# A change to a kernel

A Trainium2 kernel in raw Bass. Each change is traced through the code before it is run; then its result is given, and at the end why.

## The inputs

From the reference program:

~~~python
kernel_name = 'mk_seq_postln_d2_jaxref_r8_2f73bf'
~~~

The reference program's inputs, by name, type and shape:

~~~text
L0_attn_x: float32 [4, 1024, 128]
L0_attn_w_qkv: float32 [128, 384]
L0_attn_b_qkv: float32 [384]
L0_attn_w_proj: float32 [128, 128]
L0_attn_b_proj: float32 [128]
L0_ffn_Wr: float32 [128, 8]
L0_ffn_br: float32 [8]
L0_ffn_W1: float32 [8, 128, 512]
L0_ffn_b1: float32 [8, 512]
L0_ffn_W2: float32 [8, 512, 128]
L0_ffn_b2: float32 [8, 128]
L1_attn_Wq: float32 [128, 128]
L1_attn_bq: float32 [128]
L1_attn_Wk: float32 [128, 128]
L1_attn_bk: float32 [128]
L1_attn_Wv: float32 [128, 128]
L1_attn_bv: float32 [128]
L1_attn_Wo: float32 [128, 128]
L1_attn_bo: float32 [128]
L1_ffn_router_w: float32 [32, 128]
L1_ffn_router_bias: float32 [32]
L1_ffn_gate_w: float32 [32, 128, 128]
L1_ffn_up_w: float32 [32, 128, 128]
L1_ffn_down_w: float32 [32, 128, 128]
L1_ffn_sgate_w: float32 [512, 128]
L1_ffn_sup_w: float32 [512, 128]
L1_ffn_sdown_w: float32 [128, 512]
~~~

## The kernel

This version passes the check below. Parts that the changes do not touch are left out, as marked.

~~~python
import numpy as np
from collections import deque, namedtuple
from contextlib import ExitStack
import concourse.bass as bass
from concourse import mybir
fp32 = mybir.dt.float32
bf16 = mybir.dt.bfloat16
i32 = mybir.dt.int32
u32 = mybir.dt.uint32
ALU = mybir.AluOpType
ACT = mybir.ActivationFunctionType
AX = mybir.AxisListType
P = 128
BATCH, SEQ, C = 4, 1024, 128
N = BATCH * SEQ
TILES = N // P
TB = SEQ // P
HALF = 512
HEADS, HD = 16, 8
EPS = 1e-5
STEPS_A = 4
E0, H0, K0 = 8, 512, 2
# ... lines 23 to 30 left out
GH = 4
# ... lines 32 to 42 left out
class Order:
    def __init__(self, engine, sem, base=0):
        self.engine, self.sem, self.base, self.count = engine, sem, base, 0
    def done(self, instruction):
        self.count += 1
        instruction.then_inc(self.sem, 1)
        self.engine.wait_ge(self.sem, self.base + self.count)
class Later:
    def __init__(self, engine, sem, count=0):
        self.engine, self.sem, self.count = engine, sem, count
    def mark(self, instruction):
        self.count += 1
        instruction.then_inc(self.sem, 1)
    def ready(self):
        self.engine.wait_ge(self.sem, self.count)
# ... lines 58 to 63 left out
def wait_past(engine, sem, count):
    if not isinstance(count, int) or count > 0:
        engine.wait_ge(sem, count)
AHEAD, AHEAD1 = 2, 2
class Spaced:
    def __init__(self, pool, landed):
        self.pool, self.landed, self.count = pool, landed, 0
    def start(self, **transfer):
        lap, u = divmod(self.count, len(self.landed))
# ... lines 73 to 75 left out
        self.count += 1
def wait_landed(engine, landed, count):
    ahead = len(landed)
    for u in range(ahead):
        if count > u:
            engine.wait_ge(landed[u], (count + ahead - 1 - u) // ahead * 16)
# ... lines 82 to 92 left out
def stage_setup(nc, G, I):
    with ExitStack() as ctx:
        M = Mem(nc, ctx)
        filled, shaped = M.sem("filled"), M.sem("shaped")
        G.spent = M.sems
        with nc.Block() as block:
            @block.gpsimd
            def _(pool):
                pool.memset(G.ident[:], 0.0).then_inc(filled, 1)
# ... lines 102 to 117 left out
                pool.affine_select(out=G.ident[:], in_=G.ident[:], compare_op=ALU.not_equal, fill=1.0,
# ... lines 119 to 122 left out
def emit_clear(engine, dst, value, cleared):
    rows, width = dst.shape
    each = rows // P
    return engine.dma_start(dst.rearrange("(p s) c -> p s c", s=each),
                            value[:, None, :].to_broadcast([P, each, width])).then_inc(cleared, 16)
# ... lines 128 to 149 left out
def stage_linear_attention(nc, G, I, R):
    NORMED = 0
    KV = 2 * C
    OUT = C + HEADS
    PER_BANK = HALF // OUT
    with ExitStack() as ctx:
# ... lines 156 to 185 left out
        B = G.bank
# ... lines 187 to 195 left out
        with nc.Block() as block:
            @block.sync
            def _(sp):
# ... lines 199 to 207 left out
                for b in range(BATCH):
                    sp.dma_start(G.x_rows[:, b * TB:(b + 1) * TB, :],
# ... lines 210 to 213 left out
                def keep(i):
                    sp.wait_ge(norm_done, i + 1)
                    sp.dma_start(G.x_rows[:, tiles(i), :], x_new[:]).then_inc(x_kept, 16)
# ... lines 217 to 226 left out
            def _(pe):
# ... lines 228 to 253 left out
                def turn(rows, psum_done):
                    for t in range(TB):
                        mm = pe.transpose(B[TURNED[t // 4]][:, (t % 4) * P:(t % 4 + 1) * P], rows[:, t, :], G.ident[:])
# ... lines 257 to 305 left out
            def _(act):
# ... lines 307 to 343 left out
            def _(pool):
# ... lines 345 to 347 left out
                for i in range(BATCH):
                    pool.tensor_tensor(G.x_rows[:, tiles(i), :], G.x_rows[:, tiles(i), :],
                                       bproj[:, None, :].to_broadcast([P, TB, C]), ALU.add).then_inc(xb_done, 1)
                @repeat(pool, BATCH)
                def _(i):
# ... lines 353 to 357 left out
            def _(dve):
# ... lines 359 to 394 left out
                def early_choice():
# ... lines 396 to 398 left out
                    R.vec_count = order.count
                def back(i, before, more):
# ... lines 401 to 418 left out
                    for c in range(2):
                        dve.wait_ge(y_done, i * 2 + c + 1)
                        dve.tensor_tensor(y[:, 4 * c:4 * c + 4, :], B[1 + c][:].rearrange("p (t n) -> p t n", t=4),
                                          G.x_rows[:, bass.ds(i * TB + 4 * c, 4), :], ALU.add).then_inc(y_taken, 1)
# ... lines 423 to 439 left out
                    assert order.count == STEPS_A
# ... lines 441 to 448 left out
        self.E, self.K, self.G = experts, chosen, G
# ... lines 450 to 525 left out
def stage_route0(nc, G, I, R, W, S):
    BITS = 30
    with ExitStack() as ctx:
# ... lines 529 to 534 left out
        count, tried, spread = M.sb("count", [P, 3], bf16), M.sb("tried", [P, 3]), M.sb("spread", [P, E0])
# ... lines 536 to 543 left out
        row = M.sb("row_of", [P, K0, TILES])
        row_i, lane_i, slot_i = [M.sb(name, [P, K0, TILES], i32) for name in ("row_i", "lane_i", "slot_i")]
        lane, slot = M.sb("lane_of", [P, K0, TILES], bf16), M.sb("slot_of", [P, K0, TILES], bf16)
        in_slot = M.sb("in_slot", [P, K0, TILES, SLOT_TILES], bf16)
        in_lane = M.sb("in_lane", [P, K0, TILES, P], bf16)
        whose = M.sb("whose", [P, K0, TILES, 2, SLOT_TILES], bf16)
# ... lines 550 to 555 left out
        B = G.bank
        over = lambda v: v[:, None, :].to_broadcast([P, TILES, E0])
        with nc.Block() as block:
            @block.sync
            def _(sp):
# ... lines 561 to 570 left out
            def _(pool):
# ... lines 572 to 574 left out
                for k in range(K0):
# ... lines 576 to 579 left out
                for k in range(K0):
# ... lines 581 to 585 left out
            def _(act):
                emit_exp(act, R, 1)
                for k in range(K0):
# ... lines 589 to 591 left out
            def _(pe):
# ... lines 593 to 595 left out
                for c in range(2):
                    mm = pe.transpose(B[0][:, c * P:(c + 1) * P], flat[:, c * P:(c + 1) * P], G.ident[:])
                mm.then_inc(gateT_psum, 1)
                for i in range(BITS // 2):
                    pe.wait_ge(cnt_in, i + 1)
                    pe.matmul(B[1][:, 0:3], same_expert[:], count[:], start=True, stop=True).then_inc(cnt_out, 1)
# ... lines 602 to 608 left out
                for k in range(K0):
                    pe.wait_ge(by_tile, k + 1)
                    pe.wait_ge(by_lane, k + 1)
                    for half in range(HALVES):
                        pe.wait_ge(lanes_done, k * HALVES + half + 1)
                        for t in range(half * each, (half + 1) * each):
                            mm = pe.matmul(B[7][:, 0:2 * SLOT_TILES], in_lane[:, k, t, :],
                                           whose[:, k, t].rearrange("p x s -> p (x s)"),
                                           start=(k == 0 and t == 0), stop=(k == K0 - 1 and t == TILES - 1))
                mm.then_inc(owner_psum, 1)
            @block.vector
            def _(dve):
# ... lines 621 to 635 left out
                for i in range(BITS // 2):
                    for j in range(3):
                        last = dve.tensor_scalar(compared[:, j], gateT[:], tried[:, j:j + 1], None, ALU.is_ge, ALU.add,
                                                 accum_out=count[:, j:j + 1])
# ... lines 640 to 664 left out
                for k in range(K0):
# ... lines 666 to 672 left out
                for k in range(K0):
                    dve.tensor_tensor(in_slot[:, k], G.lane_b[:, None, 0:SLOT_TILES].to_broadcast([P, TILES, SLOT_TILES]),
                                      slot[:, k, :, None].to_broadcast([P, TILES, SLOT_TILES]), ALU.is_equal).then_inc(slots_done, 1)
                for k in range(K0):
# ... lines 677 to 702 left out
def stage_experts0(nc, G, I, S, W):
    HC = H0 // P
    ST = SLOTS0 // P
    FIRST = min(SLOTS0, HALF)
    PARTS = ((0, FIRST), (FIRST, SLOTS0))
    RING = 3
    with ExitStack() as ctx:
# ... lines 710 to 712 left out
        rows = [M.sb(f"rows_{v}", [P, ST, C]) for v in ring]
# ... lines 714 to 719 left out
        B = G.bank
        with nc.Block() as block:
            @block.gpsimd
            def _(pool):
                spaced = Spaced(pool, landed)
                for e in range(E0):
                    if e >= RING:
                        pool.wait_ge(xT_psum, e - RING + 1)
                    for s in range(ST):
                        spaced.start(out=rows[e % RING][:, s, :], out_offset=None, in_=G.x_dram,
# ... lines 730 to 732 left out
            def _(sp):
# ... lines 734 to 748 left out
            def _(pe):
                def turn(e):
# ... lines 751 to 753 left out
                    for s in range(ST):
                        c, at = divmod(s * P, HALF)
                        mm = pe.transpose(B[c][:, at:at + P], rows[e % RING][:, s, :], G.ident[:])
# ... lines 757 to 785 left out
            def _(act):
# ... lines 787 to 806 left out
            def _(dve):
# ... lines 808 to 818 left out
LOAD_PARTS = 4
def emit_combine_load(sp, b, got, here, expert_out, choices):
    rows, part = SEQ * choices, SEQ * choices // LOAD_PARTS
    for q in range(LOAD_PARTS):
        t = slice(q * TB // LOAD_PARTS, (q + 1) * TB // LOAD_PARTS)
        sp.dma_start(got[:, t].rearrange("p t k c -> p t (k c)"),
                     expert_out[bass.ds(b * rows + q * part, part), :]
# ... lines 826 to 828 left out
def max_units():
    units = []
    for qt in range(TB):
        for seg in range(qt // 4 + 1):
            width = min(HALF, (qt + 1) * P - seg * HALF)
            heads = max(1, min(GH, HALF // width))
            if qt == 0:
                heads = 2
            units += [(qt, seg, h, heads, width) for h in range(0, GH, heads)]
# ... lines 838 to 871 left out
        for side, operand in enumerate((G.qa[b], G.ka[b])):
# ... lines 873 to 880 left out
def emit_load_direct(sp, G, Q, which, part):
    heads = Q.parts[which][0:GH * HD, part, :]
    rows = (G.qa, G.ka)[which][0]
    for copy in range(3):
        first = (copy * 3 * HD + part) if which == 0 else (part * 3 * HD + copy)
        sp.dma_start(rows[first:first + 3 * HD - 2:3], heads).then_inc(G.here[0], 16)
# ... lines 887 to 903 left out
def step_plan():
    def flags(n):
        return n == 0, n + 1 < STEPS, n + 2 < STEPS
    count = lambda n: sum(map(len, schedule(*flags(n))))
    base = [len(MAX_UNITS) + EARLY]
    for n in range(STEPS):
        base.append(base[-1] + count(n))
# ... lines 911 to 918 left out
Finish = namedtuple("Finish", "turn_att proj moments scale each turn_new logits softmax exp choose count place pick scatter paced")
LATER = Finish(turn_att=(12, 13), proj=(15, 16), moments=(18, 24), scale=26, each=2, turn_new=(28, 30), logits=32,
               softmax=(34, 35), exp=36, choose=(38, 45), count=45, place=(47, 49), pick=(50, 60), scatter=52, paced=4 * TB)
AT_ONCE = Finish(turn_att=(4, 5), proj=(7, 8), moments=(10, 12), scale=14, each=4, turn_new=(15, 16), logits=18,
                 softmax=(20, 20), exp=21, choose=(22, 27), count=27, place=(29, 30), pick=(31, 42), scatter=32, paced=12)
FINISH = {0: LATER, 1: LATER, 2: AT_ONCE}
QKV_UNITS = [("turn_x", 0), ("turn_x", 1), ("q", 0), ("k", 0), ("q", 1), ("k", 1), ("v", 0), ("v", 1)]
FINISH_UNITS = [("turn_att", 0), ("turn_att", 1), ("proj", 0), ("proj", 1), ("turn_new", 0), ("turn_new", 1),
                ("logits", 0), ("count", 0)]
# ... lines 928 to 930 left out
def side_units():
    at = {}
    for b in range(BATCH):
# ... lines 934 to 936 left out
        if b:
            f, base = FINISH[b - 1], b * BATCH_SLOTS
            for kind, slots in (("turn_att", f.turn_att), ("proj", f.proj), ("turn_new", f.turn_new),
                                ("logits", (f.logits,)), ("count", (f.count,))):
                for c, r in enumerate(slots):
                    assert base + r not in at
                    at[base + r] = kind, b - 1, c
    return at
SIDE_AT = side_units()
SIDE_ORDER = ([(kind, 0, c) for kind, c in QKV_UNITS] + [SIDE_AT[g] for g in sorted(SIDE_AT)]
              + [(kind, BATCH - 1, c) for kind, c in FINISH_UNITS])
SIDE_NO = {unit: n for n, unit in enumerate(SIDE_ORDER)}
def out_numbers():
    flags, base = step_plan()
    numbers = {}
    for n in range(1, STEPS):
        work = [what for slot in schedule(*flags(n)) for what in slot]
        numbers[n - 1] = base[n] + work.index(("out", -1, 0))
    return numbers
OUT_NO = out_numbers()
FIRST_UNITS, FIRST_BANKS = 6, 4
def in_second_bank(unit):
    kind, b, c = unit
    return b == BATCH - 1 and c == 1 and kind in ("turn_att", "proj", "turn_new")
SECOND_MOMENTS_AT = 26
class Chain:
    def __init__(self, M, G):
        self.G, self.bank = G, G.bank[7]
        self.w_q, self.w_k, self.w_v, self.w_o = [M.sb(f"w{x}_sb", [P, C]) for x in "qkvo"]
        self.b_q, self.b_k = M.sb("bq1_sb", [P, 1]), M.sb("bk1_sb", [P, 1])
        self.b_v, self.b_o = M.sb("bv1_sb", [P, C]), M.sb("bo_sb", [P, C])
        self.w_r, self.b_r = M.sb("wr1_sb", [P, E1]), M.sb("br1_sb", [P, E1])
        self.xT = M.sb("side_xT", [P, SEQ])
        self.stats, self.mv = M.sb("side_stats", [P, TB, 6]), M.sb("side_mv", [P, TB, 2])
        self.var_eps, self.less_mean, self.rstd, self.shift = [
            [M.sb(f"{name}_{x}", [P, TB]) for x in "qr"] for name in ("var_eps", "less_mean", "rstd", "shift")]
        self.att = [M.sb(f"att{u}", [P, TB, HEADS // GH, GH * HD]) for u in range(2)]
        self.attT = M.sb("attT_sb", [P, SEQ])
        self.logits, self.prob = M.sb("logits1", [P, TB, E1]), M.sb("prob1", [P, TB, E1])
        self.total = M.sb("total1", [P, TB])
        self.top, self.top_at = M.sb("top1", [P, TB, 8]), M.sb("top_at1", [P, TB, 8], u32)
        self.onehot = M.sb("onehot1", [P, K1, TB, E1], bf16)
        self.member, self.mask = M.sb("member1", [P, TB, E1], bf16), M.sb("mask1", [P, TB, E1], bf16)
        self.by_expert, self.scanned = M.sb("by_expert1", [P, E1, TB]), M.sb("scanned1", [P, E1, TB])
        self.goes_on = M.sb("goes_on1", [P, E1, TB])
        self.position, self.picked = M.sb("position1", [P, TB, E1]), M.sb("picked1", [P, TB, E1])
        self.start0, self.start, self.start_b = M.sb("start0", [P, E1]), M.sb("start1", [P, E1]), M.sb("start_b", [P, E1])
        self.tiles, self.delta = M.sb("part_tiles", [P, 2, E1 + 1]), M.sb("delta", [P, 2, E1])
        self.end_row = M.sb("end_row", [1, 2, E1], i32)
        self.is_expert = self.onehot[:].rearrange("p k t e -> p (k t) e")
        self.moved = self.attT[:].rearrange("p (j e) -> p j e", e=E1)
        self.move = M.sb("move", [P, TB * K1])
        self.tiles_i, self.tiles_f = M.sb("tiles_i", [P, E1], i32), M.sb("tiles_f", [P, E1])
        self.ends, self.skipped, self.compared = M.sb("ends", [P, E1]), M.sb("skipped", [P, E1]), M.sb("cmp", [P, E1])
        self.table = M.sb("table", [P, 2, 2])
        self.table_done, self.dense_done = M.sem("table_done"), M.sem("dense_done")
        self.ends_done, self.ends_cleared, self.tiles_blank = M.sem("ends_done"), M.sem("ends_cleared"), M.sem("tiles_blank")
        self.weights = M.sem("side_weights")
        self.side, self.side_read = M.sem("side"), M.sem("side_read")
        self.steps, self.start_set = M.sem("side_steps"), M.sem("start_set")
        self.var_done, self.norm_done, self.scaled = [
            [M.sem(f"{name}_{x}") for x in "qr"] for name in ("var_done", "norm_done", "scaled")]
        self.rstd_done = [M.sem(f"rstd_done_{x}") for x in "qr"]
        self.biased = M.sem("biased")
        self.exp_in, self.exp_out, self.to_count = M.sem("exp_in1"), M.sem("exp_out1"), M.sem("to_count1")
        self.rows_ready = M.sem("rows_ready")
        self.scattered = [M.sem(f"scattered{u}") for u in range(2)]
        self.xT_kept = M.sem("xT_kept")
    def x(self, b):
        return self.G.x_rows[:, tiles(b), :]
    def bank_of(self, unit):
        kind, b, c = unit
        n = SIDE_NO[unit]
        if n < FIRST_UNITS:
            return self.G.bank[n % FIRST_BANKS]
        return self.G.bank[6] if in_second_bank(unit) else self.bank
    def read_past(self, engine, unit):
        engine.wait_ge(self.side_read, SIDE_NO[unit] + 1)
    def written(self, engine, unit):
        engine.wait_ge(self.side, SIDE_NO[unit] + 1)
def emit_chain_weights(sp, S, I):
    for dst, name in ((S.w_q, "Wq"), (S.w_k, "Wk"), (S.w_v, "Wv"), (S.b_q, "bq"), (S.b_k, "bk"),
                      (S.w_o, "Wo"), (S.w_r, "Wr1")):
        sp.dma_start(dst[:], I[name]).then_inc(S.weights, 16)
    for dst, name in ((S.b_v, "bv"), (S.b_o, "bo"), (S.b_r, "br1")):
# ... lines 1022 to 1027 stand in the diff
    no = SIDE_NO[unit]
    if in_second_bank(unit):
        pe.wait_ge(S.side_read, no - 1)
    elif no >= FIRST_UNITS:
        pe.wait_ge(S.side_read, no)
    elif no >= FIRST_BANKS:
        pe.wait_ge(S.side_read, no - FIRST_BANKS + 1)
    half = range(4 * c, 4 * c + 4)
    if kind == "turn_x":
        pe.wait_ge(S.scaled[0], b * TB + 4 * c + 4)
        for t in half:
            mm = pe.transpose(bank[:, (t % 4) * P:(t % 4 + 1) * P], G.x_rows[:, b * TB + t, :], G.ident[:])
    elif kind in ("q", "k"):
        S.read_past(pe, ("turn_x", b, c))
        mm = pe.matmul(bank, (S.w_q if kind == "q" else S.w_k)[:], S.xT[:, c * HALF:(c + 1) * HALF], start=True, stop=True)
    elif kind == "v":
        for t in half:
            mm = pe.matmul(bank[:, (t % 4) * P:(t % 4 + 1) * P], S.xT[:, t * P:(t + 1) * P], S.w_v[:],
                           start=(t % 4 == 0), stop=True, skip_group_check=True)
    elif kind == "turn_att":
        if b + 1 < BATCH:
            pe.wait_ge(Q.small_read, OUT_NO[(b + 1) * QUARTERS - 1] + 1)
        for t in half:
            mm = pe.transpose(bank[:, (t % 4) * P:(t % 4 + 1) * P], S.att[b % 2][:, t].rearrange("p g e -> p (g e)"), G.ident[:])
    elif kind == "proj":
        S.read_past(pe, ("turn_att", b, 1) if b == BATCH - 1 else ("turn_att", b, c))
        for t in half:
            mm = pe.matmul(bank[:, (t % 4) * C:(t % 4 + 1) * C], S.attT[:, t * P:(t + 1) * P], S.w_o[:],
                           start=(t % 4 == 0), stop=True, skip_group_check=True)
    elif kind == "turn_new":
        pe.wait_ge(S.scaled[1], (b + 1) * TB if b == BATCH - 1 else b * TB + 4 * c + 4)
        for t in half:
            mm = pe.transpose(bank[:, (t % 4) * P:(t % 4 + 1) * P], G.x_rows[:, b * TB + t, :], G.ident[:])
    elif kind == "logits":
        S.read_past(pe, ("turn_new", b, 1))
        for t in range(TB):
            mm = pe.matmul(bank[:, t * E1:(t + 1) * E1], S.xT[:, t * P:(t + 1) * P], S.w_r[:],
                           start=(t == 0), stop=True, skip_group_check=True)
    else:
        pe.wait_ge(S.to_count, b + 1)
        flat = S.mask[:].rearrange("p t e -> p (t e)")
        pe.matmul(bank[:, 0:TB * E1], G.before_b[:], flat, start=True, stop=True, skip_group_check=True)
        mm = pe.matmul(bank[:, TB * E1:2 * TB * E1], G.ones_b[:], flat, start=False, stop=True, skip_group_check=True)
    mm.then_inc(S.side, 1)
def emit_side_scalar(act, S, Q, unit):
    kind, b, c = unit
    half = slice(c * HALF, (c + 1) * HALF)
    S.written(act, unit)
    if kind == "turn_x":
        if b > 2:
            act.wait_ge(S.xT_kept, (b - 2) * 16)
        act.activation(S.xT[:, half], S.bank_of(unit), ACT.Copy).then_inc(S.side_read, 1)
    elif kind == "turn_new":
        if b:
            act.wait_ge(S.xT_kept, b * 16)
        act.activation(S.xT[:, half], S.bank_of(unit), ACT.Copy).then_inc(S.side_read, 1)
    elif kind == "turn_att":
        if b == BATCH - 1:
            act.wait_ge(S.dense_done, 2)
        act.activation(S.attT[:, half], S.bank_of(unit), ACT.Copy).then_inc(S.side_read, 1)
    elif kind == "q":
        if b:
            act.wait_ge(Q.part_done[0], b * 3)
        act.activation(Q.full[0][:, half], S.bank_of(unit), ACT.Identity, bias=Q.b_q_scaled[:], scale=SCORE_SCALE).then_inc(S.side_read, 1)
    elif kind == "k":
        if b:
            act.wait_ge(Q.part_done[1], b * 3)
        act.activation(Q.full[1][:, half], S.bank_of(unit), ACT.Identity, bias=S.b_k[:]).then_inc(S.side_read, 1)
def emit_scale(act, S, x, b, y, first, count):
    act.wait_ge(S.norm_done[x], b + 1)
    for t in range(first, first + count):
        act.activation(S.G.x_rows[:, b * TB + t, :], y(t), ACT.Identity, bias=S.shift[x][:, t:t + 1],
                       scale=S.rstd[x][:, t:t + 1]).then_inc(S.scaled[x], 1)
def emit_part(act, S, Q, s, b, j):
    if j == 0:
        S.read_past(act, ("qk"[s], b, 1))
        if b:
            act.wait_ge(Q.parts_kept, b * 96)
    else:
        act.wait_ge(Q.rest_done[s], b + 1)
# ... lines 1108 to 1127 left out
def emit_gather0(pool, S, Q, b, t, k):
    G = S.G
    pool.indirect_dma_start(
        out=Q.got[:, t, k, :], out_offset=None, in_=G.expert_out0,
        in_offset=bass.IndirectOffsetOnAxis(ap=G.to_row0[:, b * TB + t, k:k + 1], axis=0),
        bounds_check=E0 * SLOTS0 - 1, oob_is_err=False).then_inc(Q.got_here[t // 2], 16)
def combine_pair(dve, S, Q, order, b, q):
    got, x = Q.got, S.x(b)
    dve.wait_ge(Q.got_here[q], (b + 1) * 2 * K0 * 16)
    for k in range(K0):
# ... lines 1138 to 1146 left out
def emit_combine0(pool, S, Q, b):
    G, got = S.G, Q.got
    for q in range(TB // 2):
        pool.wait_ge(Q.got_here[q], (b + 1) * 2 * K0 * 16)
    for k in range(K0):
        emit_product(pool, b, got, G.gate0, k).then_inc(Q.summed, 1)
    before = (b - 1) * 4
# ... lines 1154 to 1158 left out
    G = S.G
# ... lines 1160 to 1167 left out
def load_ends(nc, S, part, first, last, which):
    _, at = nc.values_load_multi_w_load_instructions(
# ... lines 1170 to 1202 left out
def emit_side_vector(dve, S, Q, unit):
    kind, b, c = unit
    bank = S.bank_of(unit)
    S.written(dve, unit)
    if kind == "v":
        rows = Q.v_rows[b % 2]
        if b >= 2:
            dve.wait_ge(Q.widened, (b - 1) * QUARTERS)
        for t in range(4):
            last = dve.tensor_tensor(rows[:, :, 4 * c + t, :, 0:HD],
                                     bank[:, t * P:(t + 1) * P].rearrange("p (g h e) -> p g h e", g=HEADS // GH, h=GH),
                                     S.b_v[:].rearrange("p (g h e) -> p g h e", g=HEADS // GH, h=GH), ALU.add)
        last.then_inc(S.side_read, 1)
    elif kind == "proj":
        dve.wait_ge(S.biased, b + 1)
        x = S.G.x_rows[:, b * TB + 4 * c:b * TB + 4 * c + 4, :]
        dve.tensor_tensor(x, bank.rearrange("p (t n) -> p t n", t=4), x, ALU.add).then_inc(S.side_read, 1)
    elif kind == "logits":
        dve.tensor_tensor(S.logits[:], bank[:, 0:TB * E1].rearrange("p (t e) -> p t e", e=E1),
# ... lines 1222 to 1272 left out
def place(dve, S, order, b):
    flat = lambda x: x[:].rearrange("p e t -> p (e t)")
    S.written(dve, ("count", b, 0))
    order.mark(dve.tensor_copy(S.by_expert[:], S.bank[:, TB * E1:2 * TB * E1].rearrange("p (t e) -> p e t", e=E1)))
# ... lines 1277 to 1288 left out
    dve.tensor_tensor(S.position[:], S.bank[:, 0:TB * E1].rearrange("p (t e) -> p t e", e=E1),
                      S.by_expert[:].rearrange("p e t -> p t e"), ALU.add).then_inc(S.side_read, 1)
    yield
    S.read_past(dve, ("count", b, 0))
def pick(dve, S, order, b):
    G = S.G
# ... lines 1295 to 1344 left out
    tiles_now, earlier = S.tiles[:, part, 0:E1], S.tiles[:, 0, :]
# ... lines 1346 to 1381 left out
    G, wide = S.G, [P, TB * K1, E1]
# ... lines 1383 to 1400 left out
class Queue:
# ... lines 1402 to 1405 left out
    def advance(self, count):
        for _ in range(count):
# ... lines 1408 to 1415 left out
class Qkv:
    def __init__(self, M, room):
        taken = 0
        def take(width):
            nonlocal taken
            taken += width
            return room[:, taken - width:taken]
        self.got = take(TB * K0 * C).rearrange("p (t k c) -> p t k c", t=TB, k=K0)
        self.full = [take(SEQ) for _ in range(2)]
        self.parts = [take(3 * SEQ // 2).bitcast(bf16).rearrange("p (j n) -> p j n", j=3) for _ in range(2)]
        self.v_rows = [M.sb(f"v_rows{u}", [P, HEADS // GH, TB, GH, HD + 1]) for u in range(2)]
        self.b_q_scaled = M.sb("b_q_scaled", [P, 1])
        self.got_here, self.summed = [M.sem(f"got_here{q}") for q in range(TB // 2)], M.sem("summed")
# ... lines 1429 to 1433 left out
def stage_attention(nc, G, I, S):
    with ExitStack() as ctx:
        M = Mem(nc, ctx)
        Q = Qkv(M, G.w_gu)
# ... lines 1438 to 1449 left out
        PS, B = G.psum, G.bank
        Q.small_read = small_read
        SMALL, OUT = (4, 5), 6
        _, base_of = step_plan()
# ... lines 1454 to 1458 left out
        with nc.Block() as block:
            @block.sync
            def _(sp):
# ... lines 1462 to 1491 left out
                        if s.n == GU_FROM:
                            sp.wait_ge(Q.parts_kept, BATCH * 96)
                            sp.wait_ge(S.scaled[0], BATCH * TB)
                        part = tiles(s.n - GU_FROM, E1 // 4 * 2 * H1)
                        sp.dma_start(G.w_gu[:, part], I["gu"][:, part]).then_inc(G.experts_loaded, 16)
                    if s.n == STEPS - 3:
                        sp.wait_ge(S.ends_done, 1)
                        emit_clear_ends(nc, sp, G, S, 0)
                    if s.n == STEPS - 2:
                        sp.wait_ge(pv, (STEPS - 2) * SLOTS)
                        sp.dma_start(G.w_down[:], I["down"]).then_inc(G.experts_loaded, 16)
                    if more:
                        emit_max_rows(sp, s.next())
                    if b and quarter == QUARTERS - 1:
                        keep_xT(b - 1)
                run_steps(sp, body)
                sp.wait_ge(S.xT_kept, (BATCH - 1) * 16)
            @block.gpsimd
            def _(pool):
                def gather(b, t):
                    if b and t == 0:
                        pool.wait_ge(S.scaled[0], b * TB)
                    for k in range(K0):
                        emit_gather0(pool, S, Q, b, t, k)
                for t in range(TB):
                    gather(0, t)
                pool.memset(maxima[:], -3.0e38).then_inc(preset, 1)
                for start in (S.start0, S.start):
                    pool.iota(start[:], pattern=[[REGION, E1]], base=0, channel_multiplier=0,
                              allow_small_or_imprecise_dtypes=True).then_inc(S.start_set, 1)
                pool.wait_ge(blanked, BUFS)
                pool.wait_ge(S.weights, 11 * 16)
                emit_norm(pool, S, 0, 0)
                for t in range(TB):
                    gather(1, t)
                emit_combine0(pool, S, Q, 1)
                def widen(n):
                    S.read_past(pool, ("v", n // QUARTERS, 1))
                    if n >= BUFS:
                        pool.wait_ge(pv, (n - BUFS + 1) * SLOTS)
                    pool.tensor_copy(v_wide[n % BUFS][:, :, :, PAD:PAD + HD + 1],
                                     Q.v_rows[n // QUARTERS % 2][:, n % QUARTERS]).then_inc(Q.widened, 1)
                def finish(b, r, g):
                    f = FINISH[b]
                    if r == f.moments[1] + 1:
                        emit_norm(pool, S, 1, b)
                    k, t = divmod(r - f.scatter, TB)
                    if 0 <= r - f.scatter < f.paced:
                        if t == 0:
                            wait_rows(pool, S, b, k)
                        pool.wait_ge(exps, 2 * g)
                        emit_scatter1(pool, S, b, k, t)
                widen(0)
                emit_norm(pool, S, 0, 1)
                for g in range(STEPS * SLOTS):
                    b, r = divmod(g, BATCH_SLOTS)
                    if r % SLOTS == 0 and g // SLOTS + 1 < STEPS:
                        widen(g // SLOTS + 1)
                    if b and r == BIAS_AT:
                        emit_bias(pool, S, b - 1)
                    if b + 1 < BATCH and r in REST_AT:
                        n = REST_AT.index(r)
                        (emit_rest if n < 2 else emit_last_part)(pool, S, Q, n % 2, b + 1)
                    if b + 2 < BATCH and GATHER_AT <= r < GATHER_AT + TB * K0:
                        t, k = divmod(r - GATHER_AT, K0)
                        if r == GATHER_AT:
                            pool.wait_ge(S.scaled[0], (b + 2) * TB)
                        pool.wait_ge(exps, 2 * g)
                        emit_gather0(pool, S, Q, b + 2, t, k)
                    if b + 2 < BATCH and r == COMBINE_AT:
                        pool.wait_ge(split, b * QUARTERS + r // SLOTS + 2)
                        emit_combine0(pool, S, Q, b + 2)
                    if b + 2 < BATCH and r == NORM_AT:
                        emit_norm(pool, S, 0, b + 2)
                    if b:
                        finish(b - 1, r, g)
                    if b >= 2:
                        finish(b - 2, r + BATCH_SLOTS, g)
                    if b + 1 == BATCH and r == BIAS_AT + SLOTS:
                        emit_bias(pool, S, b)
# ... lines 1572 to 1579 stand in the diff
                def emit_small(number, odd, s, what):
                    kind, ahead, u = what
                    bank = B[SMALL[odd]]
                    if number >= 2:
                        pe.wait_ge(small_read, number - 1)
                    if kind == "out":
                        pe.wait_ge(out_read, s.n + ahead + 1)
                        for t in range(4):
                            mm = pe.transpose(bank[:, t * P:(t + 1) * P], outT[(s.n + ahead) % 2][:, t * P:(t + 1) * P], G.ident[:])
                    elif u == "maxima":
                        pe.wait_ge(small_read, number)
                        pe.wait_ge(neg_done, s.n + ahead + 1)
                        mm = pe.transpose(bank[0:TB * GH, 0:P], neg_max[:], G.ident[:])
                    else:
                        b = (s.buf + ahead) % BUFS
                        qt, seg, h0, heads, width = u
                        if u == MAX_UNITS[0]:
                            t = s.next(ahead) if ahead else s
                            pe.wait_ge(here[b], loads_until(t))
                        diagonal = seg * HALF + width == (qt + 1) * P
                        plain = width - P if diagonal else width
                        for h in range(heads):
                            if plain:
                                mm = pe.matmul(bank[:, h * width:h * width + plain], qa[b][0:ROWS_MAX, h0 + h, qt * P:(qt + 1) * P],
                                               ka[b][0:ROWS_MAX, h0 + h, seg * HALF:seg * HALF + plain],
                                               start=(h == 0), stop=True, skip_group_check=True)
                            if diagonal:
                                mm = pe.matmul(bank[:, h * width + plain:(h + 1) * width],
                                               qa[b][0:ROWS_DIAGONAL, h0 + h, qt * P:(qt + 1) * P],
                                               ka[b][0:ROWS_DIAGONAL, h0 + h, qt * P:(qt + 1) * P],
                                               start=(h == 0 and plain == 0), stop=True, skip_group_check=True)
                    mm.then_inc(small, 1)
                def emit_scores(s, k, pair):
                    c, j = EXP_UNITS[k]
                    q0 = max(c * HALF, j * P)
                    if k or s.n:
                        pe.wait_ge(exps, s.n * (2 * SLOTS) + 2 * k + pair - 1)
                    for h in (2 * pair, 2 * pair + 1):
                        out = B[h][:, 0:(c + 1) * HALF - q0]
                        plain = q0 + P if q0 == j * P else q0
                        if plain < (c + 1) * HALF:
                            mm = pe.matmul(out[:, plain - q0:], ka[s.buf][0:ROWS_ALL, h, j * P:(j + 1) * P],
                                           qa[s.buf][0:ROWS_ALL, h, plain:(c + 1) * HALF], start=True, stop=True,
                                           skip_group_check=True)
                        if plain > q0:
                            mm = pe.matmul(out[:, 0:P], ka[s.buf][0:ROWS_DIAGONAL, h, j * P:(j + 1) * P],
                                           qa[s.buf][0:ROWS_DIAGONAL, h, q0:plain], start=(plain == (c + 1) * HALF), stop=True,
                                           skip_group_check=True)
                    mm.then_inc(scores, 1)
                def emit_pv(s, k):
                    c, j = EXP_UNITS[k]
                    q0 = max(c * HALF, j * P)
                    pe.wait_ge(exps, s.n * (2 * SLOTS) + 2 * k + 2)
                    if k == 0:
                        pe.wait_ge(Q.widened, s.n + 1)
                        if s.n:
                            pe.wait_ge(out_read, s.n)
                    for h in range(GH):
                        mm = pe.matmul(B[OUT][32 * h:32 * (h + 1), q0 - c * HALF:HALF],
                                       v_wide[s.buf][:, j, h, PAD * (1 - c):PAD * (1 - c) + 32],
                                       probs[k % PRING][:, h, 0:(c + 1) * HALF - q0],
                                       start=(k == 0), stop=(k == SLOTS - 1), skip_group_check=True)
                    mm.then_inc(pv, 1)
                number = 0
                for s, units in ((Step(0, 0, 0), MAX_UNITS), (Step(1, 1, 0), MAX_UNITS[:EARLY])):
                    for u in units:
                        emit_small(number, number % 2, s, ("max", 0, u))
                        number += 1
                def body(s, base, odd, flags):
                    pe.wait_ge(max_here[s.buf], s.used * 48 + 48)
                    n = 0
                    for k, slot in enumerate(schedule(*flags)):
                        behind = []
                        if slot and slot[-1][2] == "maxima":
                            slot, behind = slot[:-1], slot[-1:]
                        apart = [slot[:len(slot) // 3], slot[len(slot) // 3:2 * len(slot) // 3], slot[2 * len(slot) // 3:]]
                        for part, pair in zip(apart, (0, 1, None)):
                            for what in part:
                                emit_small(base + n, (odd + n) % 2, s, what)
                                n += 1
# ... lines 1660 to 1676 left out
            def _(act):
# ... lines 1678 to 1695 left out
                def beside(g):
# ... lines 1697 to 1704 left out
                    if b:
                        f = FINISH[b - 1]
                        if f.scale <= r < f.scale + TB // f.each:
                            emit_scale(act, S, 1, b - 1, lambda t: G.x_rows[:, (b - 1) * TB + t, :], f.each * (r - f.scale), f.each)
# ... lines 1709 to 1728 left out
            def _(dve):
# ... lines 1730 to 1753 left out
                def emit_small(number, odd, s, what, order):
                    kind, ahead, u = what
                    bank = B[SMALL[odd]]
                    dve.wait_ge(small, number + 1)
                    if kind == "out":
                        v = bank.rearrange("p (t h c e) -> p t h c e", t=4, h=GH, c=2)
# ... lines 1760 to 1770 left out
                    elif u == "maxima":
                        order.done(dve.tensor_copy(max_parts[:, 0, :], bank[0:TB * GH, 0:P]))
                        dve.tensor_tensor(max_rest[:], bank[0:TB * GH, 0:P], max_parts[:, 0, :], ALU.subtract).then_inc(small_read, 1)
# ... lines 1774 to 1776 left out
                    else:
                        qt, seg, h0, heads, width = u
                        dve.tensor_reduce(maxima[:, seg, h0:h0 + heads, qt],
                                          bank[:, 0:heads * width].rearrange("p (h k) -> p h k", h=heads),
# ... lines 1781 to 1801 left out
                def begin(b, r):
                    f = FINISH[b]
                    if r == f.moments[0]:
                        queue.add(measure(dve, S, order, 1, b, lambda t: G.x_rows[:, b * TB + t, :]))
# ... lines 1806 to 1854 left out
                S.steps_so_far = order.count
# ... lines 1856 to 1861 left out
        self.G, self.S = G, S
# ... lines 1863 to 1871 left out
FT, RING = 4, 4
# ... lines 1873 to 1888 left out
def stage_experts1(nc, G, I, S, F, out):
    with ExitStack() as ctx:
# ... lines 1891 to 1894 left out
        rows = [M.sb(f"g_rows{v}", [P, FT, C]) for v in range(RING)]
# ... lines 1896 to 1902 left out
        pair_landed = [[M.sem(f"pair_landed{v}_{q}") for q in range(2)] for v in range(GOT_RING)]
# ... lines 1904 to 1911 left out
        B = G.bank
        XT_BANK, HT_BANK, Y_BANK, OUT_BANK = B[0], B[3], B[4], B[5]
        GU = G.psum[:, 1:3, :].rearrange("p b (s x h) -> p (b s) x h", s=2, x=2)
        x_last = lambda t: G.x_rows[:, LAST * TB + t, :]
# ... lines 1916 to 1928 left out
        with nc.Block() as block:
            @block.sync
            def _(sp):
                def load(n):
# ... lines 1933 to 1936 left out
                    _, at = nc.values_load_multi_w_load_instructions(
# ... lines 1938 to 1940 left out
                    for t in range(FT):
                        sp.dma_start(rows[v][:, t, :], G.sorted1[bass.ds(at[t] * P, P), :]).then_inc(here[v], 16)
# ... lines 1943 to 1979 left out
            def _(pe):
                experts = {}
                def load_experts(n):
                    part, g = divmod(n, PART_GROUPS)
                    pe.wait_ge(table_read, part + 1)
                    _, values = nc.values_load_multi_w_load_instructions(
                        tile_tab[0:1, part, g * FT:(g + 2) * FT], engines=(mybir.EngineType.PE,),
                        min_val=0, max_val=E1 - 1, skip_runtime_bounds_check_because=
                        "the tables count experts up from 0 and take the minimum with E1 - 1")
                    experts[n], experts[n + 1] = values[:FT], values[FT:]
                def emit_table(part):
                    pe.wait_ge(S.table_done, part + 1)
                    for c in range(2):
                        mm = pe.matmul(OUT_BANK[0:1, c * P:(c + 1) * P], S.table[:, part, c:c + 1], G.ident[:],
                                       start=(c == 0), stop=True, skip_group_check=True)
                    mm.then_inc(table_psum, 1)
                def emit_xT(n):
# ... lines 1997 to 1999 left out
                    for s in range(FT):
                        mm = pe.transpose(XT_BANK[:, s * P:(s + 1) * P], rows[v][:, s, :], G.ident[:])
# ... lines 2002 to 2011 left out
                def emit_hT(n):
                    pe.wait_ge(h_done, n + 1)
                    wait_past(pe, hT_done, n)
                    for s in range(FT):
                        mm = pe.transpose(HT_BANK[:, s * P:(s + 1) * P], h[n % 2][:, s * H1:(s + 1) * H1], G.ident[:])
# ... lines 2017 to 2024 left out
                def emit_chunk(i, c):
                    m = chunk_unit(i, c)
                    pe.wait_ge(h_done, max(m - 1, GROUPS))
                    for bank, w in zip(gate_up(m), (F.w_g, F.w_u)):
                        mm = pe.matmul(bank, w[:, c * P:(c + 1) * P], F.xT(i), start=True, stop=True)
# ... lines 2030 to 2047 left out
                for n in range(GROUPS):
# ... lines 2049 to 2051 left out
                    if n == COUNT_AT:
                        emit_chain("count", 0)
# ... lines 2054 to 2084 left out
            def _(act):
# ... lines 2086 to 2151 left out
            def _(dve):
# ... lines 2153 to 2173 left out
                def emit_sums(i, q):
# ... lines 2175 to 2178 left out
                    for k in range(K1):
                        for t in (2 * q, 2 * q + 1):
                            at = i * HALF_TILES + t
                            last = dve.scalar_tensor_tensor(out=acc[:, at, :], in0=got[i % GOT_RING][:, t, k, :],
                                                            scalar=G.gate1[:, at, k:k + 1],
                                                            in1=acc[:, at, :] if k else G.x_rows[:, at, :], op0=ALU.mult, op1=ALU.add)
# ... lines 2185 to 2202 left out
                def emit_tile(i, t):
                    at = i * HALF_TILES + t
                    dve.wait_ge(tile_landed[t], K1 * 16)
                    for k in range(K1):
                        order.done(dve.scalar_tensor_tensor(out=acc[:, at, :], in0=got[i % GOT_RING][:, t, k, :],
                                                            scalar=G.gate1[:, at, k:k + 1],
                                                            in1=acc[:, at, :] if k else G.x_rows[:, at, :], op0=ALU.mult, op1=ALU.add))
# ... lines 2210 to 2275 left out
            def _(pool):
# ... lines 2277 to 2322 left out
def build(nc, I, out):
    G = Shared()
    with ExitStack() as ctx:
        M = Mem(nc, ctx)
        G.psum = ctx.enter_context(nc.psum_tensor("psum", [P, 8, HALF], fp32))
        G.bank = [G.psum[:, b, :] for b in range(8)]
        G.x_rows = M.sb("x_rows", [P, TILES, C])
        G.blank = M.sb("blank", [P, C])
        G.ident, G.ones = M.sb("ident", [P, P]), M.sb("ones_sb", [P, P])
        G.ones_b, G.before_b = M.sb("ones_b", [P, P], bf16), M.sb("before_b", [P, P], bf16)
        G.lane_b, G.tile_after_b = M.sb("lane_b", [P, P], bf16), M.sb("tile_after_b", [P, TILES], bf16)
        G.var_ready, G.rstd_ready = M.sem("var_ready"), M.sem("rstd_ready")
        G.steps, G.product_done = M.sem("steps"), M.sem("product_done")
        G.cleared = M.sem("cleared")
        G.minus_half = M.sb("minus_half", [P, TILES])
        G.q_steps = nc.dram_tensor("q_steps", [STEPS, 3, GH * HD, SEQ], bf16, kind="Internal").ap()
        G.k_steps = nc.dram_tensor("k_steps", [STEPS, 3, GH * HD, SEQ], bf16, kind="Internal").ap()
        G.xT_dram = nc.dram_tensor("xT_dram", [P, N], fp32, kind="Internal").ap()
        G.x_dram = nc.dram_tensor("x_dram", [N, C], fp32, kind="Internal").ap()
        G.sorted1 = nc.dram_tensor("sorted1", [ROWS1, C], fp32, kind="Internal").ap()
        G.expert_out1 = [nc.dram_tensor(f"expert_out1_{part}", [PART_TILES * P, C], fp32, kind="Internal").ap() for part in range(2)]
        G.expert_out0 = nc.dram_tensor("expert_out0", [E0 * SLOTS0, C], fp32, kind="Internal").ap()
        G.iota_e, G.iota_p = M.sb("iota_e", [P, E1]), M.sb("iota_p", [P, 2])
        G.iota_eb = M.sb("iota_eb", [P, E1], bf16)
        G.logits0 = M.sb("logits0", [P, TILES, E0])
        stage_setup(nc, G, I)
        G.gate0 = M.sb("gate0", [P, TILES, K0])
        G.token0, G.to_row0 = M.sb("token0", [P, SLOT_TILES], u32), M.sb("to_row0", [P, TILES, K0], u32)
        S = Chain(M, G)
        G.gate1, G.to_row1 = M.sb("gate1", [P, TILES, K1]), M.sb("to_row1", [P, TILES, K1], u32)
        G.chosen1, G.row1 = M.sb("chosen1", [P, TILES, K1], bf16), M.sb("row1", [P, TILES, K1])
        G.dense1 = M.sb("dense1", [P, TILES, K1], u32)
        G.w_gu, G.w_down, G.experts_loaded = M.sb("w_gu", [P, E1 * 2 * H1]), M.sb("w_down", [P, E1 * C]), M.sem("experts_loaded")
        G.ones_here, G.mask_rows_here = M.sem("ones_here"), M.sem("mask_rows_here")
        G.here = [M.sem(f"operands_here{b}") for b in range(BUFS)]
        with ExitStack() as operands:
# ... lines 2359 to 2363 left out
            with ExitStack() as first:
                W = Weights0(Mem(nc, first))
                with ExitStack() as choice:
                    C0 = Mem(nc, choice)
                    R = Router(C0, G, E0, K0, "r0")
# ... lines 2369 to 2373 left out
        G.acc = M.sb("acc", [P, TILES, C])
        F = Ffn(M, G, S)
        stage_experts1(nc, G, I, S, F, out)
def alibi_rows():
# ... lines 2378 to 2381 left out
    for _ in range(3):
        parts.append(value.astype(bfloat))
        value = value - parts[-1].astype(np.float32)
    rows = np.stack(parts, 1).reshape(HEADS // GH, GH, 3, SEQ).transpose(0, 2, 1, 3).reshape(HEADS // GH, 3, GH * SEQ)
    rows = np.concatenate([rows, np.ones_like(rows), np.zeros_like(rows)], 1)
    return np.tile(rows, (BATCH, 1, 1))
# ... lines 2388 to 2426 left out
    I = {k[3:]: nc.dram_tensor(k, a.shape, mybir.dt.from_np(a.dtype), kind="ExternalInput").ap()
         for k, a in arrays.items()}
# ... lines 2429 to 2432 left out
~~~

## The check

Each version is built for the chip and then run in the instruction-level simulator with its race detector on. The run must end, and the outputs must be finite and agree with the reference within bounds. A version can fail by a data race, a semaphore race, a deadlock, NaN or inf, wrong values, a read of memory that it has not written, or a refusal by the build. The simulator fills memory that was never written with NaN and refuses most reads of bytes that still belong to an earlier tile.

## Change 1, to the kernel above

~~~diff
--- before.py
+++ after.py
@@ -1022,6 +1022,10 @@
         sp.dma_start(dst[:], I[name].to_broadcast(list(dst.shape))).then_inc(S.weights, 16)
     sp.dma_start(S.goes_on[:].rearrange("p e t -> p (e t)"),
                  I["c_goes_on1"].to_broadcast([P, E1 * TB])).then_inc(S.weights, 16)
+def emit_filler(pe, S, bank, count, width):
+    rows = S.G.x_rows[:, (BATCH - 1) * TB:, :].rearrange("p t c -> p (t c)")
+    for _ in range(count):
+        pe.matmul(bank[:, 0:width], S.G.ident[:], rows[:, 0:width] if width > P else S.G.ident[:], start=True, stop=True)
 def emit_side_tensor(pe, S, Q, unit):
     kind, b, c = unit
     G, bank = S.G, S.bank_of(unit)
@@ -1572,8 +1576,12 @@
             @block.tensor
             def _(pe):
                 pe.wait_ge(S.weights, 11 * 16)
+                pe.wait_ge(Q.got_here[TB // 2 - 1], 2 * K0 * 16)
+                emit_filler(pe, S, B[SMALL[1]], 5, HALF)
                 for kind, c in QKV_UNITS:
                     emit_side_tensor(pe, S, Q, (kind, 0, c))
+                    if kind == "v":
+                        emit_filler(pe, S, B[SMALL[1]], (6, 4)[c], HALF)
                 pe.wait_ge(G.mask_rows_here, 2 * BUFS * 16)
                 pe.wait_ge(G.ones_here, BUFS * 16)
                 pe.wait_ge(rows_done, 1)
~~~

### Trace

1. Hunk one defines `emit_filler`. It reads `S.G.ident` and the last batch's part of `S.G.x_rows`, and writes `bank[:, 0:width]` with `start=True, stop=True`; it has no semaphore. Hunk two touches PE in `stage_attention`: a wait `Q.got_here[TB // 2 - 1]` at `2 * K0 * 16`, five fillers of width 512 into `B[SMALL[1]]`, then six after ("v", 0) and four after ("v", 1).

2. Names and shapes. `self.G` is set in `Chain.__init__`, and `SMALL, OUT = (4, 5), 6` precedes the block, so the bank is `B[5]`. TB = 1024/128 = 8, so the slice starts at tile 24 and holds 8 tiles of 128, which rearranges to [128, 1024]. Width 512 > 128 picks `rows[:, 0:512]`, tiles 24 to 27. The stationary operand is [128, 128] fp32 in SBUF, the moving one [128, 512] fp32, and the output [128, 512] fp32 is exactly 2 KiB. That meets the one-bank limit on a matmul output given by the Trainium skill's PSUM page.

3. Can the new wait hang? `emit_gather0` increments `Q.got_here[t // 2]` by 16. Index 3 covers t = 6 and 7 with k = 0 and 1: four transfers, 64. The constant is 2 * 2 * 16 = 64. Pool issues `gather(0, t)` for all t as its first printed work, and the only wait inside `gather` needs b nonzero. Nothing from PE stands before those transfers, so the value arrives.

4. Can other increments meet that wait? The next ones on this semaphore are `gather(1, 6)` and `gather(1, 7)`. Pool first passes `pool.wait_ge(S.scaled[0], b * TB)`, value 8. `emit_scale` needs `norm_done[0]`, which Pool raises in `emit_norm(pool, S, 0, 0)`, over the combined batch 0; `combine_pair` itself waits `(b + 1) * 2 * K0 * 16` = 64. The exact links inside `emit_norm` and `aggregate` are left out, but the normalisation of batch 0 consumes those four rows' sums. So 64 can come only from the full batch-0 set, never from partial counts of two batches. PE arriving late with the value at 128 still sees a threshold that batch 0 alone crossed.

5. Are tiles 24 to 27 written before the read? `stage_linear_attention` writes them through `sp.dma_start(G.x_rows[:, tiles(i), :], x_new[:]).then_inc(x_kept, 16)` for i = 3. The wait on `x_kept` is left out, so its place cannot be quoted. The semaphore belongs to that earlier stage, and two stages lie between; the printed attention code has no later wait for it. The tensor comes from `build`'s outer `M`, so its bytes are never reassigned. `G.ident` is filled in `stage_setup`.

6. Does anyone write tiles 24 to 27 while a filler reads? Early work touches batches 0 and 1: `gather` fills `Q.got`, `emit_scale` writes `b * TB + t`, `emit_combine0(pool, S, Q, 1)` concerns batch 1. Batch 3 starts when `b + 2 == 3`, that is b = 1: `pool.wait_ge(exps, 2 * g)` with g at least `BATCH_SLOTS` precedes its gathers, and its combine follows those on Pool. An `exps` count needs `scores`, raised by PE matmuls issued after every filler. The TensorE page states that matmuls start and complete in program order, so all fifteen reads are over by then.

7. Bank 5 against the side units. Numbers 0 to 5 take banks 0, 1, 2, 3, 0, 1; v0 and v1 are numbers 6 and 7, outside the first six, in bank 7. None is bank 5. ACT and DVE read those banks while the filler runs, which is a different bank and no collision.

8. Bank 5 against its own users. Number 0 writes bank 4, number 1 writes bank 5; DVE reads it only after `dve.wait_ge(small, number + 1)`, i.e. 2, and fillers do not raise `small`. The first fillers therefore have no reader. Number 1 has `start` true on its h = 0 matmul, which clears the bits that fillers left, so later heads overwrite fresh columns rather than add to filler data. Filler on filler is PE after PE, in order, each a closed group.

9. Counts of `S.side`: fillers increment nothing, so `SIDE_NO[unit] + 1` still holds. The wait for v1, `side_read` at 7, is met by ACT and DVE after v0 whatever PE does between; six fillers only delay.

10. No fault was found. The riskiest access is the read of batch 3 in `x_rows`, closed against later writers by `pool.wait_ge(exps, 2 * g)`; next comes bank 5, closed by `dve.wait_ge(small, number + 1)`. The forecast is that the version passes, with the unseen `x_kept` wait as the remaining doubt.

Verdict before the run: it passes the check (chance of passing: 92 in 100).

### Result

The version passed the check.

## Why change 1 passed

A near version failed with a data race:

~~~text
PsumBankConflict: PSUM bank conflict (core 0): DVE READ(psum) and the earlier PE WRITE(psum) both use PSUM bank 7, partitions 0-31, and nothing orders them: the earlier instruction is PE instruction #610 and engine DVE is only synchronized with PE instructions through #604.
Prior Instruction I-3490 :  PE Matmult out=[dt.float32@psum_set+3584:[[4096, 128], [1, 512]]] in=[dt.float32@x_rows_set+3072:[[4096, 128], [1, 512]], dt.float32@ident_set:[[128, 128], [1, 128]]] start_tensor_calc=True stop_tensor_calc=True tile_size=(128, 128) tile_position=(0, 0) 
[cut]
~~~

From that version to this one:

~~~diff
--- before.py
+++ after.py
@@ -1023,8 +1023,8 @@
     sp.dma_start(S.goes_on[:].rearrange("p e t -> p (e t)"),
                  I["c_goes_on1"].to_broadcast([P, E1 * TB])).then_inc(S.weights, 16)
-def emit_filler(pe, S, count, width):
+def emit_filler(pe, S, bank, count, width):
+    rows = S.G.x_rows[:, (BATCH - 1) * TB:, :].rearrange("p t c -> p (t c)")
     for _ in range(count):
-        pe.matmul(S.bank[:, 0:width], S.G.ident[:], S.G.x_rows[:, (BATCH - 1) * TB:, :].rearrange("p t c -> p (t c)")[:, 0:width],
-                  start=True, stop=True)
+        pe.matmul(bank[:, 0:width], S.G.ident[:], rows[:, 0:width] if width > P else S.G.ident[:], start=True, stop=True)
 def emit_side_tensor(pe, S, Q, unit):
     kind, b, c = unit
@@ -1578,9 +1578,9 @@
                 pe.wait_ge(S.weights, 11 * 16)
                 pe.wait_ge(Q.got_here[TB // 2 - 1], 2 * K0 * 16)
-                emit_filler(pe, S, 5, HALF)
+                emit_filler(pe, S, B[SMALL[1]], 5, HALF)
                 for kind, c in QKV_UNITS:
                     emit_side_tensor(pe, S, Q, (kind, 0, c))
                     if kind == "v":
-                        emit_filler(pe, S, (6, 4)[c], HALF)
+                        emit_filler(pe, S, B[SMALL[1]], (6, 4)[c], HALF)
                 pe.wait_ge(G.mask_rows_here, 2 * BUFS * 16)
                 pe.wait_ge(G.ones_here, BUFS * 16)
~~~

The easiest place to break is the filler after `("v", 0)`. That unit is number 6 in `SIDE_ORDER`, outside `FIRST_UNITS`, so `bank_of` gives bank 7. Its last matmul raises `S.side`, and DVE then reads bank 7 in `emit_side_vector` until it raises `side_read`. The next side unit waits for that read with `pe.wait_ge(S.side_read, no)`, but a filler has no wait.

The near version wrote `S.bank[:, 0:width]`, which is bank 7. Its message shows the PE output at `psum_set+3584` (7 * 512) with `x_rows_set+3072` (24 * 128) as input, so the writer is a filler. DVE was synchronized through #604 and the clash is at #610. The difference of six matches the six fillers after v0, so the reader is likely v0's `tensor_tensor`.

The passing version hands over `B[SMALL[1]]`, bank 5. No first QKV unit uses it (banks 0, 1, 2, 3, 0, 1, 7, 7). Its printed DVE reader waits `dve.wait_ge(small, number + 1)`, which fillers never raise, and PE issues the small unit after all fifteen fillers. The deciding rule, that two engines on one bank and quadrant need an order, comes from the message and from the Trainium skill's PSUM page.

The trace in hindsight. The forecast was right. Step 7 decided it: it places v0 and v1 in bank 7 and the fillers in bank 5. Step 8 closes bank 5 against its later reader. The recounts hold: 4 transfers * 16 = 64 for the new wait, 5 + 6 + 4 = 15 fillers, and `side_read` at 7 for v1.

Step 5 rested on the left-out `x_kept` wait, and step 4 on left-out parts of `emit_norm` and `aggregate`. The pass leaves neither the `x_rows` read nor the new wait with a reported fault in the simulator; a chip run is not run.

To carry over. When unsynchronised filler matmuls are added between units on PE, list each bank with an ACT or DVE read or write that nothing orders against the fillers, and check that the filler's bank is not among them.
